# A change to a kernel

A Trainium2 kernel in raw Bass. Each change is traced through the code before it is run; then its result is given, and at the end why.

## The inputs

The reference program's inputs, by name, type and shape:

~~~text
x: float32 [8, 256, 256]
ctx_1024: float32 [8, 256, 256]
mask_BxS2_bk0: bool [8, 256]
mask_BxS2_ff1: float32 [8, 256]
g_xattn: float32 [2]
g_ffn: float32 [2]
L0_xattn_ln_x_w: float32 [256]
L0_xattn_ln_x_b: float32 [256]
L0_xattn_ln_l_w: float32 [256]
L0_xattn_ln_l_b: float32 [256]
L0_xattn_Wq: float32 [256, 512]
L0_xattn_Wkv: float32 [256, 1024]
L0_xattn_q_scale: float32 [64]
L0_xattn_k_scale: float32 [64]
L0_xattn_Wo: float32 [512, 256]
L0_xattn_ln_o_w: float32 [256]
L0_xattn_ln_o_b: float32 [256]
L0_ffn_Wq: float32 [256, 1024]
L0_ffn_bq: float32 [1024]
L0_ffn_Wk: float32 [256, 1024]
L0_ffn_bk: float32 [1024]
L0_ffn_Wv: float32 [256, 1024]
L0_ffn_bv: float32 [1024]
L0_ffn_Wr: float32 [256, 16]
L0_ffn_br: float32 [16]
L0_ffn_Wo: float32 [256, 256]
L0_ffn_bo: float32 [256]
L1_xattn_wq: float32 [256, 256]
L1_xattn_wk: float32 [256, 256]
L1_xattn_wv: float32 [256, 256]
L1_xattn_ln_gamma: float32 [256]
L1_xattn_ln_beta: float32 [256]
L1_xattn_dense_w: float32 [256, 256]
L1_xattn_dense_b: float32 [256]
L1_ffn_gate_w: float32 [256, 8]
L1_ffn_experts: float32 [8, 256, 256]
~~~

## The kernel

This version passes the check below. Parts that the changes do not touch are left out, as marked.

~~~python
from contextlib import ExitStack
import concourse.bass as bass
from concourse import mybir
F32 = mybir.dt.float32
F16 = mybir.dt.float16
I32 = mybir.dt.int32
U32 = mybir.dt.uint32
U8 = mybir.dt.uint8
ALU = mybir.AluOpType
ACT = mybir.ActivationFunctionType
AX = mybir.AxisListType.X
P = 128
B, S, D = 8, 256, 256
NT = S // P
ND = D // P
HA, DH = 8, 64
INNER = HA * DH
KV = 2 * S
KT = KV // P
UNITS = HA * NT
OFF = 1e30
NH_B, NA_B = 16, 4
ROW_B = 7 * DH + 2
BIAS_B = 11 * DH
HC, DC = 16, 16
HP_C = P // DC
E, M = 8, 32
SINKHORN = 8
class Chain:
    def __init__(self, eng, sem):
        self.eng, self.sem, self.base, self.n = eng, sem, 0, 0
    def step(self, ins):
        self.n += 1
        return ins.then_inc(self.sem, 1)
    def wait(self):
        if isinstance(self.base, int) and self.base + self.n <= 0:
            return
        self.eng.wait_ge(self.sem, self.base + self.n)
    def mark(self):
        self.per, self.n = self.n, 0
        return self.per
    def leave(self, base):
        self.base, self.n = 0, base
def need(eng, sem, value):
    if isinstance(value, int) and value <= 0:
        return
    eng.wait_ge(sem, value)
def build(nc, io, stages=4):
    with ExitStack() as ctx:
        def sb(name, shape, dt=F32):
            return ctx.enter_context(nc.sbuf_tensor(name, shape, dt))
        def sem(name):
            return ctx.enter_context(nc.semaphore(name))
        pe_, dve_, act_, pool_ = nc.tensor, nc.vector, nc.scalar, nc.gpsimd
        banks = [ctx.enter_context(nc.psum_tensor(f"bank{i}", [P, 512], F32)) for i in range(8)]
        def bank16(i):
            return banks[i][:, :].bitcast(F16)
        def heads(ap):
            return ap.rearrange("p (h d) -> p h d", d=DH)
        def across(ap, n):
            return ap.unsqueeze(2).broadcast_to([P, ap.shape[1], n])
# ... lines 62 to 174 left out
        att_c = carve([P, NT, D])
        attT_c = carve([P, ND, S])
        y_c = carve([P, NT, D])
        stat_y = sb("stat_y", [P, NT, 6])
# ... lines 179 to 229 left out
        c_kv_ps = sem("c_kv_ps"); c_var = sem("c_var"); c_rstd = sem("c_rstd"); c_qn = sem("c_qn")
        c_kvn = sem("c_kvn"); c_kvg = sem("c_kvg"); c_kvb = sem("c_kvb"); c_kp = sem("c_kp"); c_qT_ps = sem("c_qT_ps")
        c_relu = sem("c_relu"); c_qp = sem("c_qp"); c_qown = sem("c_qown"); c_qown_act = sem("c_qown_act"); c_sum_ps = sem("c_sum_ps"); c_kvm = sem("c_kvm")
        c_num_ps = sem("c_num_ps"); c_att = sem("c_att"); c_aT_ps = sem("c_aT_ps"); c_aT = sem("c_aT")
        c_y_ps = sem("c_y_ps"); c_yvar = sem("c_yvar"); c_yrstd = sem("c_yrstd"); c_yg = sem("c_yg"); c_x = sem("c_x")
# ... lines 235 to 241 left out
        def pool_late(pool, ch):
            def token_rstd(n, wait_for):
                pool.wait_ge(n_var, n + 1)
                ch.step(pool_.tensor_tensor(rstd_n[:, 0, :], mv_n[:, :, 1], eps5[:, :], ALU.add))
                ch.wait()
                pool_.tensor_tensor(rstd_n[:, 1, :], rstd_n[:, 0, :], half[:, :], ALU.pow).then_inc(n_rstd, 1)
# ... lines 248 to 252 left out
            pool.wait_ge(n_h, N16)
            with pool.Fori(0, N16) as i:
                xt = x_all[:, i, :]
                pool_.tensor_tensor(xt, xt, bo_b[:, :], ALU.add).then_inc(b_bias, 1)
# ... lines 257 to 272 left out
            for b in range(2):
                choose(b, b)
            with pool.Fori(1, B // 2) as i:
                for par in range(2):
                    choose(2 * i + par, par)
# ... lines 278 to 281 left out
            pool.wait_ge(c_w_in, 16 * 9)
            for r in range(2):
                ch.step(pool_.tensor_scalar(gated_rows[:, r, :], norm_rows[:, r, :], gates[:, 1:2], 1.0, ALU.mult,
                                            ALU.mult))
            ch.wait()
            pool.wait_ge(n_hT, 2 * N16)
            start = ch.n
            def linear(b, par):
                need(pool, c_q_ps, b - 1)
                need(pool, c_cT_ps, b - 1)
                pool_.tensor_copy(hT[:, par, :, :].unsqueeze(1), hT_all[:, bass.ds(b, 1), :, :])
                pool_.tensor_copy(ctx_b[:, par, :, :], c_all[:, bass.ds(NT * b, NT), :]).then_inc(c_cur, 1)
                need(pool, c_var, b + 1)
                ch.step(pool_.tensor_tensor(rstd_c[:, 1, :], mv_c[:, :, 1], eps6[:, 0:6], ALU.add))
                ch.wait()
                ch.step(pool_.tensor_tensor(rstd_c[:, 0, :], rstd_c[:, 1, :], half[:, 0:6], ALU.pow))
                ch.wait()
                ch.step(pool_.tensor_tensor(rstd_c[:, 1, :], rstd_c[:, 0, :], mv_c[:, :, 0], ALU.mult))
                ch.wait()
                pool_.tensor_tensor(rstd_c[:, 1, :], rstd_c[:, 1, :], minus1[:, 0:6], ALU.mult).then_inc(c_rstd, 1)
                need(pool, c_kvg, b + 1)
                rows4 = norm_rows[:, 1:2, :].broadcast_to([P, 2 * NT, D])
                kv4 = kv_c[:, :, :, :].rearrange("p t w d -> p (t w) d")
                pool_.tensor_tensor(kv4, kv4, rows4, ALU.add).then_inc(c_kvb, 1)
                need(pool, c_yvar, b + 1)
                ch.step(pool_.tensor_tensor(rstd_y[:, 0, :], mv_y[:, :, 1], eps6[:, 0:NT], ALU.add))
                ch.wait()
                pool_.tensor_tensor(rstd_y[:, 1, :], rstd_y[:, 0, :], half[:, 0:NT], ALU.pow).then_inc(c_yrstd, 1)
                need(pool, c_yg, b + 1)
                ch.step(pool_.tensor_tensor(y_c[:, :, :], y_c[:, :, :],
                                            gated_rows[:, 1:2, :].broadcast_to([P, NT, D]), ALU.add))
                ch.wait()
                pool.sem_inc(held_pool, 1)
                xt = x_all[:, bass.ds(NT * b, NT), :]
                pool_.tensor_tensor(xt, xt, y_c[:, :, :], ALU.add).then_inc(c_x, 1)
            for b in range(2):
                linear(b, b)
            per = (ch.n - start) // 2
            with pool.Fori(1, B // 2) as i:
                for par in range(2):
                    ch.base, ch.n = start + per * (2 * i + par), 0
                    linear(2 * i + par, par)
            ch.leave(start + per * B)
            if stages < 4:
                return
            token_rstd(2, c_x)
        def dve_late(dve, ch):
            def hold(semaphore, value):
                dve.wait_ge(semaphore, value)
                if not isinstance(value, int):
                    dve.sem_inc(held, 1)
            def norm_tokens(n, last_x):
                dve.wait_ge(*last_x)
                start = ch.n
                with dve.Fori(0, N16) as i:
                    dve_.bn_stats(stat_n[:, i, :], x_all[:, i, :]).then_inc(dve_steps, 1)
                ch.n = start + N16
                ch.wait()
                for i in range(N16):
                    last = dve_.bn_aggr(mv_n[:, i, :], stat_n[:, i, :])
                last.then_inc(n_var, 1)
                dve.wait_ge(n_rstd, n + 1)
                with dve.Fori(0, N16) as i:
                    dve_.tensor_scalar(h_all[:, i, :], x_all[:, i, :], mv_n[:, i, 0:1], rstd_n[:, 1, bass.ds(i, 1)],
                                       ALU.subtract, ALU.mult).then_inc(n_h, 1)
# ... lines 347 to 367 left out
            def attend(b, par):
# ... lines 369 to 376 left out
                def maximum(j):
                    need(dve, b_s_ps, NA_B * b + j + 1)
                    dve_.tensor_reduce(negmax_b[:, j, :], banks[2 + j % 2][:, :].rearrange("p (t n) -> p t n", n=S),
                                       AX, ALU.max, negate=True).then_inc(b_max, 1)
                def copy_pT(j):
                    need(dve, b_pT_ps, NA_B * b + j + 1)
                    need(dve, b_pv, NA_B * b + j - 1)
                    dve_.tensor_copy(probsT[:, j % 2, :], banks[4 + j % 2][:, :]).then_inc(b_pT[0], 1)
# ... lines 385 to 409 left out
            for b in range(2):
                attend(b, b)
            per = (ch.n - start) // 2
            with dve.Fori(1, B // 2) as i:
                for par in range(2):
                    ch.base, ch.n = start + per * (2 * i + par), 0
                    attend(2 * i + par, par)
            ch.leave(start + per * B)
            if stages < 3:
                return
            norm_tokens(1, (b_x, B))
            dve.wait_ge(consts, 1)
            dve.wait_ge(c_w_in, 16 * 9)
            start = ch.n
            def linear(b):
                need(dve, c_q_ps, b + 1)
                for t in range(NT):
                    ch.step(dve_.bn_stats(stat_c[:, t, :], banks[1][:, D * t:D * t + D]))
                need(dve, c_kv_ps, b + 1)
                for t in range(NT):
                    for w in range(2):
                        ch.step(dve_.bn_stats(stat_c[:, 2 + 2 * t + w, :], banks[2 + t][:, D * w:D * w + D]))
                hold(dve_steps, ch.base + ch.n)
                if not isinstance(b, int) or b:
                    hold(c_kvn, b)
                for i in range(6):
                    last = dve_.bn_aggr(mv_c[:, i, :], stat_c[:, i, :])
                last.then_inc(c_var, 1)
                need(dve, c_rstd, b + 1)
                need(dve, c_qT_ps, b)
                for t in range(NT):
                    last = dve_.tensor_scalar(qn_c[:, t, :], banks[1][:, D * t:D * t + D], mv_c[:, t, 0:1],
                                              rstd_c[:, 0, t:t + 1], ALU.subtract, ALU.mult)
                last.then_inc(c_qn, 1)
                need(dve, c_kvn, b + 1)
                kv4 = kv_c[:, :, :, :].rearrange("p t w d -> p (t w) d")
                dve_.tensor_tensor(kv4, kv4, norm_rows[:, 0:1, :].broadcast_to([P, 2 * NT, D]), ALU.mult)\
                    .then_inc(c_kvg, 1)
                need(dve, c_relu, b + 1)
                dve_.tensor_scalar(qpT_c[:, :, :], qpT_c[:, :, :], 1e-6, None, ALU.add).then_inc(c_qp, 1)
                need(dve, c_qp, b + 1)
                need(dve, c_num_ps, b)
                dve_.tensor_tensor(q_own[:, 0, :, :, :],
                                   qpT_c[:, 0, :].rearrange("p (r n) -> p n r", n=DC).unsqueeze(2)
                                   .broadcast_to([P, DC, HP_C, DC]),
                                   head_cols[:, :].unsqueeze(1).unsqueeze(3).broadcast_to([P, DC, HP_C, DC]),
                                   ALU.mult).then_inc(c_qown, 1)
                need(dve, c_kvb, b + 1)
                need(dve, c_sum_ps, b)
                ch.step(dve_.tensor_scalar(kp_c[:, :, :], kv_c[:, :, 0, :], 0.0, 1e-6, ALU.max, ALU.add))
                ch.wait()
                for t in range(NT):
                    mt = em[:, bass.ds(NT * b + t, 1)]
                    dve_.tensor_scalar(kp_c[:, t, :], kp_c[:, t, :], mt, None, ALU.mult)
                    last = dve_.tensor_scalar(v_ones[:, t, :, 0:P],
                                              kv_c[:, t, 1, :].rearrange("p (a n) -> p a n", n=P), mt, None, ALU.mult)
                last.then_inc(c_kp, 1)
                need(dve, c_sum_ps, b + 1)
                need(dve, c_num_ps, b)
                for dt in range(ND):
                    ch.step(dve_.tensor_tensor(kv_own[:, dt, :], banks[5][:, S * dt:S * dt + P], head_block[:, :],
                                               ALU.mult))
                ch.wait()
                for dt in range(ND):
                    dve_.tensor_reduce(kv_block[:, dt, 0:DC], kv_own[:, dt, :].rearrange("p (h e) -> p e h", e=DC), AX,
                                       ALU.add)
                    last = dve_.tensor_copy(kv_block[:, dt, DC:DC + 1], banks[5][:, S * dt + P:S * dt + P + 1])
                last.then_inc(c_kvm, 1)
                need(dve, c_num_ps, b + 1)
                for dt in range(ND):
                    num = banks[6 + dt][:, 0:DC * (DC + 1)].rearrange("p (n e) -> p n e", e=DC + 1)
                    ch.step(dve_.tensor_scalar(den_c[:, dt, :], num[:, :, DC], 1e-6, None, ALU.add))
                ch.wait()
                ch.step(dve_.reciprocal(den_c[:, :, :], den_c[:, :, :]))
                ch.wait()
                need(dve, c_aT_ps, b)
                for dt in range(ND):
                    num = banks[6 + dt][:, 0:DC * (DC + 1)].rearrange("p (n e) -> p n e", e=DC + 1)
                    last = dve_.tensor_tensor(att_c[:, dt, :].rearrange("p (n e) -> p n e", e=DC), num[:, :, 0:DC],
                                              across(den_c[:, dt, :], DC), ALU.mult)
                last.then_inc(c_att, 1)
                need(dve, c_y_ps, b + 1)
                need(dve, c_x, b)
                ch.step(dve_.tensor_tensor(y_c[:, :, :], banks[5][:, :].rearrange("p (t n) -> p t n", n=D),
                                           norm_rows[:, 2:3, :].broadcast_to([P, NT, D]), ALU.add))
                ch.wait()
                for t in range(NT):
                    ch.step(dve_.bn_stats(stat_y[:, t, :], y_c[:, t, :]))
                hold(dve_steps, ch.base + ch.n)
                for t in range(NT):
                    last = dve_.bn_aggr(mv_y[:, t, :], stat_y[:, t, :])
                last.then_inc(c_yvar, 1)
                need(dve, c_yrstd, b + 1)
                for t in range(NT):
                    ch.step(dve_.tensor_scalar(y_c[:, t, :], y_c[:, t, :], mv_y[:, t, 0:1], rstd_y[:, 1, t:t + 1],
                                               ALU.subtract, ALU.mult))
                ch.wait()
                dve_.tensor_tensor(y_c[:, :, :], y_c[:, :, :], gated_rows[:, 0:1, :].broadcast_to([P, NT, D]),
                                   ALU.mult).then_inc(c_yg, 1)
            linear(0)
            per = ch.n - start
            with dve.Fori(1, B) as b:
                ch.base, ch.n = start + per * b, 0
                linear(b)
            ch.leave(start + per * B)
            if stages < 4:
                return
            norm_tokens(2, (c_x, B))
            dve.wait_ge(e_logit_ps, 1)
            flat = gate_e[:, :, :, :].rearrange("p t b e -> p (t b) e")
            dve_.tensor_scalar(gate_e[:, :, :, :].rearrange("p t b e -> p (t b e)"), banks[0][:, 0:N16 * E], 1e-6, None,
# ... lines 521 to 534 left out
            sinkhorn(0)
            per = ch.n - start
            with dve.Fori(1, SINKHORN) as i:
                ch.base, ch.n = start + per * i, 0
                sinkhorn(i)
            ch.leave(start + per * SINKHORN)
            dve.wait_ge(e_gT_ps, 1)
            ch.step(dve_.tensor_copy(gateT[:, :], banks[2][0:B * E, 0:S]))
# ... lines 543 to 590 left out
        def act_late(act):
            def copy_hT(n, sums):
                for b in range(B):
                    act.wait_ge(n_ps, B * n + b + 1)
                    for dt in range(ND):
                        extra = dict(accum_out=h_sum[:, dt, b:b + 1]) if sums else {}
                        act_.activation(hT_all[:, b, dt, :], banks[b][:, S * dt:S * dt + S], ACT.Copy, **extra)\
                            .then_inc(n_hT, 1)
            copy_hT(0, True)
            def attend(b, par):
                def high(j):
                    need(act, b_qk_ps, NA_B * b + j + 1)
                    w, bank = head_w[:, par, j, :], banks[j % 2]
                    act_.activation(q_high[:, j, :], bank[:, 0:S], ACT.Identity, bias=w[:, BIAS_B:BIAS_B + 1])
                    act_.activation(k_both[:, j, :], bank[:, S:2 * S], ACT.Identity,
                                    bias=w[:, BIAS_B + 1:BIAS_B + 2]).then_inc(b_hi, 1)
                def exps(j):
                    need(act, b_max, NA_B * b + j + 1)
                    need(act, b_pT_ps, NA_B * b + j - 1)
                    for t in range(NT):
                        last = act_.activation(probs[:, j % 2, S * t:S * t + S], banks[2 + j % 2][:, S * t:S * t + S],
                                               ACT.Exp, bias=negmax_b[:, j, t:t + 1], scale=1.0,
                                               accum_out=rowsum_b[:, t, j:j + 1])
                    last.then_inc(b_ex, 1)
                def copy_pT(j):
                    need(act, b_pT_ps, NA_B * b + j + 1)
                    need(act, b_pv, NA_B * b + j - 1)
                    act_.activation(probsT[:, j % 2, :], banks[4 + j % 2][:, :], ACT.Copy).then_inc(b_pT[1], 1)
                high(0)
                high(1)
                need(act, b_v_ps, b + 1)
                act_.activation(v_b[:, :, :], banks[6][:, :].rearrange("p (t n) -> p t n", t=NT), ACT.Copy)\
                    .then_inc(b_v, 1)
                high(2)
# ... lines 625 to 631 left out
                need(act, b_oT_ps, b + 1)
                act_.activation(oT_b[:, :, :], banks[6][:, :].rearrange("p (k n) -> p k n", n=S), ACT.Copy)\
                    .then_inc(b_oT, 1)
            for b in range(2):
                attend(b, b)
            with act.Fori(1, B // 2) as i:
                for par in range(2):
                    attend(2 * i + par, par)
            if stages < 3:
                return
            copy_hT(1, False)
            def linear(b):
                need(act, c_cT_ps, b + 1)
                act_.activation(ctxT[:, :, :], banks[0][:, :].rearrange("p (k n) -> p k n", n=S), ACT.Copy)\
                    .then_inc(c_cT, 1)
                need(act, c_rstd, b + 1)
                need(act, c_kp, b)
                for t in range(NT):
                    for w in range(2):
                        i = 2 + 2 * t + w
                        last = act_.activation(kv_c[:, t, w, :], banks[2 + t][:, D * w:D * w + D], ACT.Identity,
                                               bias=rstd_c[:, 1, i:i + 1], scale=rstd_c[:, 0, i:i + 1])
                last.then_inc(c_kvn, 1)
                need(act, c_qT_ps, b + 1)
                need(act, c_num_ps, b)
                for dt in range(ND):
                    last = act_.activation(qpT_c[:, dt, :], banks[4][:, S * dt:S * dt + S], ACT.Relu,
                                           bias=norm_cols[:, 1, dt:dt + 1], scale=norm_cols[:, 0, dt:dt + 1])
                last.then_inc(c_relu, 1)
                need(act, c_qp, b + 1)
                for h in range(HP_C):
                    last = act_.activation(q_own[:, 1, :, h, :], qpT_c[:, 1, :].rearrange("p (r n) -> p n r", n=DC),
                                           ACT.Copy, scale=head_cols[:, h:h + 1])
                last.then_inc(c_qown_act, 1)
                need(act, c_aT_ps, b + 1)
                act_.activation(attT_c[:, :, :], banks[4][:, :].rearrange("p (k n) -> p k n", n=S), ACT.Copy)\
                    .then_inc(c_aT, 1)
            act.wait_ge(c_w_in, 16 * 9)
            linear(0)
            with act.Fori(1, B) as b:
                linear(b)
            if stages < 4:
                return
            copy_hT(2, False)
            for b in range(B):
                act.wait_ge(e_xg_ps, b + 1)
                act_.activation(xgT[:, :, :, b, :], banks[b % 2][:, :].rearrange("p (a e m) -> p a e m", a=ND, m=M),
                                ACT.Copy).then_inc(e_xg, 1)
            for e in range(1, E, 2):
                act.wait_ge(e_yT_ps, e + 1)
                act_.activation(yT[:, :, :, e, :], banks[4 + e % 4][:, :].rearrange("p (a b m) -> p a b m", a=ND, m=M),
                                ACT.Copy).then_inc(e_yT[1], 1)
            for b in range(B):
                act.wait_ge(e_y_ps, b + 1)
                if b >= 2:
                    act.wait_ge(e_o_ps, b - 1)
                for half_e in range(2):
                    g = 2 * b + half_e
                    last = act_.activation(y_e[:, b % 2, half_e, :], banks[b % 2][:, D * half_e:D * half_e + D],
                                           ACT.Copy, scale=slot_cols[:, 1, g:g + 1])
                last.then_inc(e_y, 1)
        def pe_late(pe):
            def transposes_h(n, waits):
                for semaphore, value in waits:
                    pe.wait_ge(semaphore, value)
                for b in range(B):
                    pe.wait_ge(n_h, N16 * n + NT * b + NT)
                    for dt in range(ND):
                        for t in range(NT):
                            last = pe_.transpose(banks[b][:, S * dt + P * t:S * dt + P * t + P],
                                                 h_all[:, NT * b + t, P * dt:P * dt + P], ident[:, :])
                    last.then_inc(n_ps, 1)
# ... lines 704 to 787 left out
            for b in range(2):
                attend(b, b)
            with pe.Fori(1, B // 2) as i:
                for par in range(2):
                    attend(2 * i + par, par)
            if stages < 3:
                return
            transposes_h(1, [])
            pe.wait_ge(n_hT, 2 * N16)
            pe.wait_ge(c_w_in, 16 * 9)
            pe.wait_ge(consts, 1)
            def linear(b, par):
                need(pe, c_cur, b + 1)
                for k in range(ND):
                    for t in range(NT):
                        last = pe_.transpose(banks[0][:, S * k + P * t:S * k + P * t + P],
                                             ctx_b[:, par, t, P * k:P * k + P], ident[:, :])
                last.then_inc(c_cT_ps, 1)
                for t in range(NT):
                    for k in range(ND):
                        last = pe_.matmul(banks[1][:, D * t:D * t + D], hT[:, par, k, P * t:P * t + P],
                                          w_c[:, 0, k, :], start=k == 0, stop=k == ND - 1)
                last.then_inc(c_q_ps, 1)
                need(pe, c_cT, b + 1)
                for t in range(NT):
                    for k in range(ND):
                        last = pe_.matmul(banks[2 + t][:, :], ctxT[:, k, P * t:P * t + P], w_c[:, 1:3, k, :],
                                          start=k == 0, stop=k == ND - 1)
                last.then_inc(c_kv_ps, 1)
                need(pe, c_qn, b + 1)
                for k in range(ND):
                    for t in range(NT):
                        last = pe_.transpose(banks[4][:, S * k + P * t:S * k + P * t + P],
                                             qn_c[:, t, P * k:P * k + P], ident[:, :])
                last.then_inc(c_qT_ps, 1)
                need(pe, c_kp, b + 1)
                need(pe, c_yvar, b)
                for dt in range(ND):
                    for t in range(NT):
                        last = pe_.matmul(banks[5][:, S * dt:S * dt + P + 1], kp_c[:, t, P * dt:P * dt + P],
                                          v_ones[:, t, dt, :], start=t == 0, stop=t == NT - 1)
                last.then_inc(c_sum_ps, 1)
                need(pe, c_qown, b + 1)
                need(pe, c_qown_act, b + 1)
                need(pe, c_kvm, b + 1)
                for dt in range(ND):
                    for n in range(DC):
                        at = (DC + 1) * n
                        last = pe_.matmul(banks[6 + dt][:, at:at + DC + 1], q_own[:, dt, n, :, :],
                                          kv_block[:, dt, :], start=True, stop=True)
                last.then_inc(c_num_ps, 1)
                need(pe, c_att, b + 1)
                for k in range(ND):
                    for t in range(NT):
                        last = pe_.transpose(banks[4][:, S * k + P * t:S * k + P * t + P],
                                             att_c[:, t, P * k:P * k + P], ident[:, :])
                last.then_inc(c_aT_ps, 1)
                need(pe, c_aT, b + 1)
                for t in range(NT):
                    for k in range(ND):
                        last = pe_.matmul(banks[5][:, D * t:D * t + D], attT_c[:, k, P * t:P * t + P],
                                          dense_c[:, k, :], start=k == 0, stop=k == ND - 1)
                last.then_inc(c_y_ps, 1)
            for b in range(2):
                linear(b, b)
            with pe.Fori(1, B // 2) as i:
                for par in range(2):
                    linear(2 * i + par, par)
            if stages < 4:
                return
            transposes_h(2, [])
            pe.wait_ge(n_hT, 3 * N16)
            pe.wait_ge(e_in, 32)
            for b in range(B):
# ... lines 862 to 867 left out
            def column_sums(i):
                need(pe, e_gate, i + 1)
                for t in range(NT):
                    last = pe_.matmul(banks[1][:, 0:B * E], ones[:, :], gate_e[:, t, :, :], start=t == 0,
                                      stop=t == NT - 1)
                last.then_inc(e_col_ps, 1)
            column_sums(0)
            with pe.Fori(1, SINKHORN) as i:
                column_sums(i)
            pe.wait_ge(e_gate, SINKHORN + 1)
# ... lines 878 to 885 left out
            for g in range(4):
                n = B * E // 4
                last = pe_.matmul(banks[4 + g][:, :], ones16[:, :], spread16[:, n * g:n * g + n, :], start=True,
                                  stop=True)
            last.then_inc(e_rows_ps, 1)
            for b in range(B):
# ... lines 892 to 911 left out
            def slots_by_row(b):
                if b >= 2:
                    pe.wait_ge(e_y, b - 1)
                for half_e in range(2):
                    for f in range(ND):
                        last = pe_.transpose(banks[b % 2][:, D * half_e + P * f:D * half_e + P * f + P],
                                             yT[:, f, b, 4 * half_e:4 * half_e + 4, :], ident[:, :])
                last.then_inc(e_y_ps, 1)
# ... lines 920 to 980 left out
        def _(pool):
# ... lines 982 to 991 left out
            ch.step(pool_.memset(head_cols[:, :], 1.0))
            ch.step(pool_.iota(token_row[:, :], [[1, S]], base=0, channel_multiplier=0,
                               allow_small_or_imprecise_dtypes=True))
            ch.step(pool_.iota(token_col[:, :], [[P, NT]], base=0, channel_multiplier=1,
                               allow_small_or_imprecise_dtypes=True))
            ch.step(pool_.iota(slot_key[:, :, :], [[1, E], [E, M]], base=1, channel_multiplier=0,
                               allow_small_or_imprecise_dtypes=True))
            ch.wait()
            blocks = head_block[:, :].rearrange("p (h c) -> p h c", c=DC)
            for view, inner in ((blocks, [[0, DC]]), (head_cols[:, :], [])):
                for base, sign in ((0, 1), (DC - 1, -1)):
                    ch.step(pool_.affine_select(out=view, in_=view, compare_op=ALU.is_ge, fill=0.0, base=base,
                                                pattern=[[-sign * DC, HP_C]] + inner, channel_multiplier=sign))
# ... lines 1005 to 1014 left out
            start = ch.n
            def rstd(b):
                need(pool, a_var, b + 1)
                need(pool, a_xn, b)
                ch.step(pool_.tensor_tensor(tiny_a[:, 0, :], mv_a[:, :, 1], eps5[:, 0:KT], ALU.add))
                ch.wait()
                ch.step(pool_.tensor_tensor(rstd_a[:, :], tiny_a[:, 0, :], half[:, 0:KT], ALU.pow))
                ch.wait()
                lat, t = rstd_a[:, NT:KT], tiny_a[:, 1, NT:KT]
                ch.step(pool_.tensor_tensor(t, lat, lat, ALU.mult))
                ch.wait()
                ch.step(pool_.tensor_tensor(t, t, mv_a[:, NT:KT, 1], ALU.mult))
                ch.wait()
                ch.step(pool_.tensor_tensor(t, t, eps5[:, 0:NT], ALU.add))
                ch.wait()
                ch.step(pool_.tensor_tensor(t, t, half[:, 0:NT], ALU.pow))
                ch.wait()
                pool_.tensor_tensor(lat, lat, t, ALU.mult).then_inc(a_rstd, 1)
            def norms(b, i):
                need(pool, a_ss, 6 * b + i + 1)
                pool_.tensor_tensor(rnorm[:, i, :], sumsq[:, i, :], half[:, 0:HA], ALU.pow).then_inc(a_rn, 1)
            def low(b, i):
                need(pool, a_hi, 6 * b + i + 1)
                dst = kk16[:, i, :, :] if i < KT else qq16[:, i - KT, :, :]
                pool_.tensor_tensor(dst[:, :, DH:2 * DH], heads(normed[:, i % 2, :]), dst[:, :, 0:DH],
                                    ALU.subtract).then_inc(a_lo, 1)
            def out_rstd(b, qt):
                need(pool, a_ovar, NT * b + qt + 1)
                ch.step(pool_.tensor_tensor(rstd_o[:, 0:1], mv_o[:, 1:2], eps5[:, 0:1], ALU.add))
                ch.wait()
                pool_.tensor_tensor(rstd_o[:, 1:2], rstd_o[:, 0:1], half[:, 0:1], ALU.pow).then_inc(a_orstd, 1)
            def residual(b, qt):
                need(pool, a_y, NT * b + qt + 1)
                ch.step(pool_.tensor_tensor(y_a[:, :], y_a[:, :], ln_o[:, 0, :], ALU.mult))
                ch.wait()
                ch.step(pool_.tensor_tensor(y_a[:, :], y_a[:, :], ln_o[:, 1, :], ALU.add))
                ch.wait()
                pool.sem_inc(held_pool, 1)
                xt = x_all[:, NT * b + qt, :]
                pool_.tensor_tensor(xt, xt, y_a[:, :], ALU.add).then_inc(a_x, 1)
# ... lines 1055 to 1074 left out
        def _(dve):
# ... lines 1076 to 1080 left out
            def hold(semaphore, value):
                if isinstance(value, int) and value <= 0:
                    return
                dve.wait_ge(semaphore, value)
                if not isinstance(value, int):
                    dve.sem_inc(held, 1)
            def token_tile(b, t):
                return c_all[:, NT * b + t, :] if t < NT else x_all[:, NT * b + t - NT, :]
            def stats(b):
                for t in range(KT):
                    ch.step(dve_.bn_stats(stat_a[:, t, :], token_tile(b, t)))
                hold(dve_steps, ch.base + ch.n)
                hold(a_xn, b)
                for t in range(KT):
                    last = dve_.bn_aggr(mv_a[:, t, :], stat_a[:, t, :])
                last.then_inc(a_var, 1)
            def norm(b):
                need(dve, a_rstd, b + 1)
                need(dve, a_xT_ps, ND * b)
                for t in range(KT):
                    last = dve_.tensor_scalar(xn_a[:, t, :], token_tile(b, t), mv_a[:, t, 0:1], rstd_a[:, t:t + 1],
                                              ALU.subtract, ALU.mult)
                last.then_inc(a_xn, 1)
            def head_sums(b, i):
                need(dve, a_sq, 6 * b + i + 1)
                ch.step(dve_.tensor_reduce(sumsq[:, i, :], heads(square[:, i % 2, :]), AX, ALU.add))
                ch.wait()
                dve_.tensor_scalar(sumsq[:, i, :], sumsq[:, i, :], 1e-24, None, ALU.max).then_inc(a_ss, 1)
# ... lines 1109 to 1118 left out
            def transposed(b, j):
                need(dve, a_kqT_ps, 8 * b + j + 1)
                if j < KT:
                    dst, src = kT16[:, :, P * j:P * j + P], j
                else:
                    qt, v = divmod(j - KT, 2)
                    dst, src = qT16[:, v, :, P * qt:P * qt + P], (4 + v if qt == 0 else v)
                dve_.tensor_copy(dst, bank16(src).rearrange("p (h n) -> p h n", h=HA)).then_inc(a_kqT, 1)
            def maximum(b, u):
                need(dve, a_ex, UNITS * b + u - 1)
                hold(a_s_ps, UNITS * b + u + 1)
                dve_.tensor_tensor_reduce(out=scores[:, u % 2, :], in0=banks[2 + u % 2][:, :], in1=mask_row[:, :],
                                          scale=-8.0, scalar=3e38, op0=ALU.add, op1=ALU.min,
                                          accum_out=negmax[:, u:u + 1]).then_inc(a_max, 1)
            def copy_pT(b, u):
                need(dve, a_pT_ps, UNITS * b + u + 1)
                need(dve, a_pv, UNITS * b + u - 1)
                dve_.tensor_copy(probsT[:, u % 2, :], banks[4 + u % 2][:, :]).then_inc(a_pT[0], 1)
            def divide(b, qt):
                need(dve, a_pv, UNITS * b + HA * (qt + 1))
                ch.step(dve_.reciprocal(recip_a[:, :], rowsum[:, HA * qt:HA * qt + HA]))
                ch.wait()
                need(dve, a_oT_ps, NT * b + qt)
                dve_.tensor_tensor(heads(o_a[:, :]), heads(banks[6 + qt][:, :]), across(recip_a[:, :], DH),
                                   ALU.mult).then_inc(a_on, 1)
            def out_stats(b, qt):
                need(dve, a_wo_ps, NT * b + qt + 1)
                ch.step(dve_.bn_stats(stat_o[:, :], banks[1][:, 0:D]))
                hold(dve_steps, ch.base + ch.n)
                dve_.bn_aggr(mv_o[:, :], stat_o[:, :]).then_inc(a_ovar, 1)
            def out_norm(b, qt):
                need(dve, a_orstd, NT * b + qt + 1)
                need(dve, a_x, NT * b + qt)
                dve_.tensor_scalar(y_a[:, :], banks[1][:, 0:D], mv_o[:, 0:1], rstd_o[:, 1:2], ALU.subtract,
                                   ALU.mult).then_inc(a_y, 1)
# ... lines 1154 to 1196 left out
        def _(act):
            def row(ap):
                return ap.unsqueeze(0).broadcast_to([P, ap.shape[0]])
# ... lines 1200 to 1208 left out
            act.wait_ge(small_in, SMALL * 16)
            act_.activation(gates[:, :], gates[:, :], ACT.Tanh).then_inc(gates_ready, 1)
            def copy_xT(b):
                for dt in range(ND):
# ... lines 1213 to 1218 left out
            def squares(b, i):
                need(act, a_kq_ps, 6 * b + i + 1)
                need(act, a_ss, 6 * b + i - 1)
                act_.activation(square[:, i % 2, :], banks[i][:, :], ACT.Square).then_inc(a_sq, 1)
            def high(b, i):
                need(act, a_kn, 6 * b + i + 1)
                n = heads(normed[:, i % 2, :])
                if i < KT:
                    act_.activation(kk16[:, i, :, 0:DH], n, ACT.Copy).then_inc(a_hi, 1)
                else:
                    q = qq16[:, i - KT, :, :]
                    act_.activation(q[:, :, 0:DH], n, ACT.Copy)
                    act_.activation(q[:, :, 2 * DH:3 * DH], n, ACT.Copy).then_inc(a_hi, 1)
            def copy_v(b, t):
                need(act, a_v_ps, KT * b + t + 1)
                act_.activation(v_a[:, t, :], banks[6 + t % 2][:, :], ACT.Copy).then_inc(a_v, 1)
            def exps(b, u):
                need(act, a_max, UNITS * b + u + 1)
                need(act, a_pT_ps, UNITS * b + u - 1)
                act_.activation(probs[:, u % 2, :], scores[:, u % 2, :], ACT.Exp, bias=negmax[:, u:u + 1], scale=-1.0,
                                accum_out=rowsum[:, u:u + 1]).then_inc(a_ex, 1)
            def copy_pT(b, u):
                need(act, a_pT_ps, UNITS * b + u + 1)
                need(act, a_pv, UNITS * b + u - 1)
                act_.activation(probsT[:, u % 2, :], banks[4 + u % 2][:, :], ACT.Copy).then_inc(a_pT[1], 1)
            def copy_oT(b, qt):
                need(act, a_oT_ps, NT * b + qt + 1)
                need(act, a_wo_ps, NT * b + qt)
                act_.activation(oT_a[:, :, :], banks[0][:, :].rearrange("p (k n) -> p k n", n=P), ACT.Copy)\
                    .then_inc(a_oT, 1)
# ... lines 1249 to 1273 left out
        def _(pe):
            def transposes_x(b):
                need(pe, a_xn, b + 1)
                need(pe, a_on, NT * b)
                for dt in range(ND):
# ... lines 1279 to 1281 left out
                    last.then_inc(a_xT_ps, 1)
            def project(bank, t, w, done):
                for k in range(ND):
                    last = pe_.matmul(banks[bank][:, :], xT_a[:, k, P * t:P * t + P], w[:, k, :], start=k == 0,
                                      stop=k == ND - 1)
                last.then_inc(done, 1)
# ... lines 1288 to 1301 left out
            def project_v(b, t):
                need(pe, a_v, KT * b + t - 1)
                project(6 + t % 2, t, wkv_a[:, :, INNER:], a_v_ps)
# ... lines 1305 to 1348 left out
            def transposes_o(b, qt):
                need(pe, a_on, NT * b + qt + 1)
                for k in range(INNER // P):
                    last = pe_.transpose(banks[0][:, P * k:P * k + P], o_a[:, P * k:P * k + P], ident[:, :])
                last.then_inc(a_oT_ps, 1)
            def out_project(b, qt):
                need(pe, a_oT, NT * b + qt + 1)
                need(pe, a_y, NT * b + qt)
                for k in range(INNER // P):
                    last = pe_.matmul(banks[1][:, 0:D], oT_a[:, k, :], wo_a[:, k, :], start=k == 0,
                                      stop=k == INNER // P - 1)
                last.then_inc(a_wo_ps, 1)
# ... lines 1361 to 1395 left out
SMALL = 8
def kernel(**inputs):
# ... lines 1398 to 1411 left out
    for name, value in laid.items():
        a = np.ascontiguousarray(value)
        arrays[f"in_{name}"] = a
        io[name] = nc.dram_tensor(f"in_{name}", a.shape, mybir.dt.from_np(a.dtype), kind="ExternalInput").ap()
    io["out"] = nc.dram_tensor("out_0", (B, S, D), F32, kind="ExternalOutput").ap()
# ... lines 1417 to 1419 left out
~~~

## The check

Each version is built for the chip and then run in the instruction-level simulator with its race detector on. The run must end, and the outputs must be finite and agree with the reference within bounds. A version can fail by a data race, a semaphore race, a deadlock, NaN or inf, wrong values, a read of memory that it has not written, or a refusal by the build. The simulator fills memory that was never written with NaN and refuses most reads of bytes that still belong to an earlier tile. The race detector takes semaphore waits and drains, with what follows from them, as order. Queue order serves between TensorE's matmuls and transposes, except in the row-tile case below; on another engine it does not order a compute instruction's write after an earlier compute instruction's read, whatever the distance. It also counts as data races, when nothing orders them, two engines on one PSUM bank and 32-partition quadrant, reads included; two matmuls from different row tiles of one tiling mode into one bank and quadrant; and two Pool instructions in which different Q7 cores both read or both write the same 16 partitions, the cores being counted from each operand's start partition. A wait on an engine's compute instruction covers its earlier compute instructions. Most reads of SBUF or PSUM bytes last written under another tensor's name are refused, padding included.

## Change 1, to the kernel above

~~~diff
--- before.py
+++ after.py
@@ -285,12 +285,12 @@
                                             ALU.mult))
             ch.wait()
             pool.wait_ge(n_hT, 2 * N16)
-            start = ch.n
-            def linear(b, par):
+            def current(b, par):
                 need(pool, c_q_ps, b - 1)
                 need(pool, c_cT_ps, b - 1)
                 pool_.tensor_copy(hT[:, par, :, :].unsqueeze(1), hT_all[:, bass.ds(b, 1), :, :])
                 pool_.tensor_copy(ctx_b[:, par, :, :], c_all[:, bass.ds(NT * b, NT), :]).then_inc(c_cur, 1)
+            def rstd(b):
                 need(pool, c_var, b + 1)
                 ch.step(pool_.tensor_tensor(rstd_c[:, 1, :], mv_c[:, :, 1], eps6[:, 0:6], ALU.add))
                 ch.wait()
@@ -299,14 +299,17 @@
                 ch.step(pool_.tensor_tensor(rstd_c[:, 1, :], rstd_c[:, 0, :], mv_c[:, :, 0], ALU.mult))
                 ch.wait()
                 pool_.tensor_tensor(rstd_c[:, 1, :], rstd_c[:, 1, :], minus1[:, 0:6], ALU.mult).then_inc(c_rstd, 1)
+            def add_beta(b):
                 need(pool, c_kvg, b + 1)
                 rows4 = norm_rows[:, 1:2, :].broadcast_to([P, 2 * NT, D])
                 kv4 = kv_c[:, :, :, :].rearrange("p t w d -> p (t w) d")
                 pool_.tensor_tensor(kv4, kv4, rows4, ALU.add).then_inc(c_kvb, 1)
+            def out_rstd(b):
                 need(pool, c_yvar, b + 1)
                 ch.step(pool_.tensor_tensor(rstd_y[:, 0, :], mv_y[:, :, 1], eps6[:, 0:NT], ALU.add))
                 ch.wait()
                 pool_.tensor_tensor(rstd_y[:, 1, :], rstd_y[:, 0, :], half[:, 0:NT], ALU.pow).then_inc(c_yrstd, 1)
+            def residual(b):
                 need(pool, c_yg, b + 1)
                 ch.step(pool_.tensor_tensor(y_c[:, :, :], y_c[:, :, :],
                                             gated_rows[:, 1:2, :].broadcast_to([P, NT, D]), ALU.add))
@@ -314,14 +317,26 @@
                 pool.sem_inc(held_pool, 1)
                 xt = x_all[:, bass.ds(NT * b, NT), :]
                 pool_.tensor_tensor(xt, xt, y_c[:, :, :], ALU.add).then_inc(c_x, 1)
-            for b in range(2):
-                linear(b, b)
-            per = (ch.n - start) // 2
-            with pool.Fori(1, B // 2) as i:
+            def turn(i, par, first=True, second=True, third=True):
+                if first:
+                    current(i + 2, par)
+                if second:
+                    add_beta(i + 1)
+                if first:
+                    rstd(i + 2)
+                if third:
+                    out_rstd(i)
+                    residual(i)
+            turn(-2, 0, second=False, third=False)
+            turn(-1, 1, third=False)
+            fore, per = ch.n, 5
+            with pool.Fori(0, B // 2 - 1) as i:
                 for par in range(2):
-                    ch.base, ch.n = start + per * (2 * i + par), 0
-                    linear(2 * i + par, par)
-            ch.leave(start + per * B)
+                    ch.base, ch.n = fore + per * (2 * i + par), 0
+                    turn(2 * i + par, par)
+            ch.leave(fore + per * (B - 2))
+            turn(B - 2, 0, first=False)
+            turn(B - 1, 1, first=False, second=False)
             if stages < 4:
                 return
             token_rstd(2, c_x)
@@ -420,8 +435,7 @@
             norm_tokens(1, (b_x, B))
             dve.wait_ge(consts, 1)
             dve.wait_ge(c_w_in, 16 * 9)
-            start = ch.n
-            def linear(b):
+            def stats(b):
                 need(dve, c_q_ps, b + 1)
                 for t in range(NT):
                     ch.step(dve_.bn_stats(stat_c[:, t, :], banks[1][:, D * t:D * t + D]))
@@ -435,16 +449,19 @@
                 for i in range(6):
                     last = dve_.bn_aggr(mv_c[:, i, :], stat_c[:, i, :])
                 last.then_inc(c_var, 1)
+            def norm_q(b):
                 need(dve, c_rstd, b + 1)
                 need(dve, c_qT_ps, b)
                 for t in range(NT):
                     last = dve_.tensor_scalar(qn_c[:, t, :], banks[1][:, D * t:D * t + D], mv_c[:, t, 0:1],
                                               rstd_c[:, 0, t:t + 1], ALU.subtract, ALU.mult)
                 last.then_inc(c_qn, 1)
+            def times_gamma(b):
                 need(dve, c_kvn, b + 1)
                 kv4 = kv_c[:, :, :, :].rearrange("p t w d -> p (t w) d")
                 dve_.tensor_tensor(kv4, kv4, norm_rows[:, 0:1, :].broadcast_to([P, 2 * NT, D]), ALU.mult)\
                     .then_inc(c_kvg, 1)
+            def own_queries(b):
                 need(dve, c_relu, b + 1)
                 dve_.tensor_scalar(qpT_c[:, :, :], qpT_c[:, :, :], 1e-6, None, ALU.add).then_inc(c_qp, 1)
                 need(dve, c_qp, b + 1)
@@ -454,6 +471,7 @@
                                    .broadcast_to([P, DC, HP_C, DC]),
                                    head_cols[:, :].unsqueeze(1).unsqueeze(3).broadcast_to([P, DC, HP_C, DC]),
                                    ALU.mult).then_inc(c_qown, 1)
+            def keys_values(b):
                 need(dve, c_kvb, b + 1)
                 need(dve, c_sum_ps, b)
                 ch.step(dve_.tensor_scalar(kp_c[:, :, :], kv_c[:, :, 0, :], 0.0, 1e-6, ALU.max, ALU.add))
@@ -464,6 +482,7 @@
                     last = dve_.tensor_scalar(v_ones[:, t, :, 0:P],
                                               kv_c[:, t, 1, :].rearrange("p (a n) -> p a n", n=P), mt, None, ALU.mult)
                 last.then_inc(c_kp, 1)
+            def own_sums(b):
                 need(dve, c_sum_ps, b + 1)
                 need(dve, c_num_ps, b)
                 for dt in range(ND):
@@ -475,6 +494,7 @@
                                        ALU.add)
                     last = dve_.tensor_copy(kv_block[:, dt, DC:DC + 1], banks[5][:, S * dt + P:S * dt + P + 1])
                 last.then_inc(c_kvm, 1)
+            def divide(b):
                 need(dve, c_num_ps, b + 1)
                 for dt in range(ND):
                     num = banks[6 + dt][:, 0:DC * (DC + 1)].rearrange("p (n e) -> p n e", e=DC + 1)
@@ -488,6 +508,7 @@
                     last = dve_.tensor_tensor(att_c[:, dt, :].rearrange("p (n e) -> p n e", e=DC), num[:, :, 0:DC],
                                               across(den_c[:, dt, :], DC), ALU.mult)
                 last.then_inc(c_att, 1)
+            def out_stats(b):
                 need(dve, c_y_ps, b + 1)
                 need(dve, c_x, b)
                 ch.step(dve_.tensor_tensor(y_c[:, :, :], banks[5][:, :].rearrange("p (t n) -> p t n", n=D),
@@ -499,6 +520,7 @@
                 for t in range(NT):
                     last = dve_.bn_aggr(mv_y[:, t, :], stat_y[:, t, :])
                 last.then_inc(c_yvar, 1)
+            def out_norm(b):
                 need(dve, c_yrstd, b + 1)
                 for t in range(NT):
                     ch.step(dve_.tensor_scalar(y_c[:, t, :], y_c[:, t, :], mv_y[:, t, 0:1], rstd_y[:, 1, t:t + 1],
@@ -506,12 +528,35 @@
                 ch.wait()
                 dve_.tensor_tensor(y_c[:, :, :], y_c[:, :, :], gated_rows[:, 0:1, :].broadcast_to([P, NT, D]),
                                    ALU.mult).then_inc(c_yg, 1)
-            linear(0)
-            per = ch.n - start
-            with dve.Fori(1, B) as b:
-                ch.base, ch.n = start + per * b, 0
-                linear(b)
-            ch.leave(start + per * B)
+            def turn(i, first=True, second=True, third=True):
+                if second:
+                    norm_q(i + 1)
+                if third:
+                    divide(i)
+                if second:
+                    times_gamma(i + 1)
+                if first:
+                    stats(i + 2)
+                if second:
+                    own_queries(i + 1)
+                if third:
+                    out_stats(i)
+                if second:
+                    keys_values(i + 1)
+                if third:
+                    out_norm(i)
+                if second:
+                    own_sums(i + 1)
+            turn(-2, second=False, third=False)
+            turn(-1, third=False)
+            fore, per = ch.n, 17
+            with dve.Fori(0, B - 2) as i:
+                ch.base, ch.n = fore + per * i, 0
+                turn(i)
+                assert ch.n == per
+            ch.leave(fore + per * (B - 2))
+            turn(B - 2, first=False)
+            turn(B - 1, first=False, second=False)
             if stages < 4:
                 return
             norm_tokens(2, (c_x, B))
@@ -640,10 +685,11 @@
             if stages < 3:
                 return
             copy_hT(1, False)
-            def linear(b):
+            def copy_ctxT(b):
                 need(act, c_cT_ps, b + 1)
                 act_.activation(ctxT[:, :, :], banks[0][:, :].rearrange("p (k n) -> p k n", n=S), ACT.Copy)\
                     .then_inc(c_cT, 1)
+            def norm_kv(b):
                 need(act, c_rstd, b + 1)
                 need(act, c_kp, b)
                 for t in range(NT):
@@ -652,24 +698,40 @@
                         last = act_.activation(kv_c[:, t, w, :], banks[2 + t][:, D * w:D * w + D], ACT.Identity,
                                                bias=rstd_c[:, 1, i:i + 1], scale=rstd_c[:, 0, i:i + 1])
                 last.then_inc(c_kvn, 1)
+            def relu(b):
                 need(act, c_qT_ps, b + 1)
                 need(act, c_num_ps, b)
                 for dt in range(ND):
                     last = act_.activation(qpT_c[:, dt, :], banks[4][:, S * dt:S * dt + S], ACT.Relu,
                                            bias=norm_cols[:, 1, dt:dt + 1], scale=norm_cols[:, 0, dt:dt + 1])
                 last.then_inc(c_relu, 1)
+            def own_queries(b):
                 need(act, c_qp, b + 1)
                 for h in range(HP_C):
                     last = act_.activation(q_own[:, 1, :, h, :], qpT_c[:, 1, :].rearrange("p (r n) -> p n r", n=DC),
                                            ACT.Copy, scale=head_cols[:, h:h + 1])
                 last.then_inc(c_qown_act, 1)
+            def copy_attT(b):
                 need(act, c_aT_ps, b + 1)
-                act_.activation(attT_c[:, :, :], banks[4][:, :].rearrange("p (k n) -> p k n", n=S), ACT.Copy)\
+                act_.activation(attT_c[:, :, :], banks[5][:, :].rearrange("p (k n) -> p k n", n=S), ACT.Copy)\
                     .then_inc(c_aT, 1)
+            def turn(i, first=True, second=True, third=True):
+                if second:
+                    norm_kv(i + 1)
+                    relu(i + 1)
+                if third:
+                    copy_attT(i)
+                if first:
+                    copy_ctxT(i + 2)
+                if second:
+                    own_queries(i + 1)
             act.wait_ge(c_w_in, 16 * 9)
-            linear(0)
-            with act.Fori(1, B) as b:
-                linear(b)
+            turn(-2, second=False, third=False)
+            turn(-1, third=False)
+            with act.Fori(0, B - 2) as i:
+                turn(i)
+            turn(B - 2, first=False)
+            turn(B - 1, first=False, second=False)
             if stages < 4:
                 return
             copy_hT(2, False)
@@ -796,7 +858,7 @@
             pe.wait_ge(n_hT, 2 * N16)
             pe.wait_ge(c_w_in, 16 * 9)
             pe.wait_ge(consts, 1)
-            def linear(b, par):
+            def project(b, par):
                 need(pe, c_cur, b + 1)
                 for k in range(ND):
                     for t in range(NT):
@@ -809,17 +871,21 @@
                                           w_c[:, 0, k, :], start=k == 0, stop=k == ND - 1)
                 last.then_inc(c_q_ps, 1)
                 need(pe, c_cT, b + 1)
+                need(pe, c_kvn, b)
                 for t in range(NT):
                     for k in range(ND):
                         last = pe_.matmul(banks[2 + t][:, :], ctxT[:, k, P * t:P * t + P], w_c[:, 1:3, k, :],
                                           start=k == 0, stop=k == ND - 1)
                 last.then_inc(c_kv_ps, 1)
+            def transposes_q(b):
                 need(pe, c_qn, b + 1)
+                need(pe, c_relu, b)
                 for k in range(ND):
                     for t in range(NT):
                         last = pe_.transpose(banks[4][:, S * k + P * t:S * k + P * t + P],
                                              qn_c[:, t, P * k:P * k + P], ident[:, :])
                 last.then_inc(c_qT_ps, 1)
+            def keys_by_values(b):
                 need(pe, c_kp, b + 1)
                 need(pe, c_yvar, b)
                 for dt in range(ND):
@@ -827,6 +893,7 @@
                         last = pe_.matmul(banks[5][:, S * dt:S * dt + P + 1], kp_c[:, t, P * dt:P * dt + P],
                                           v_ones[:, t, dt, :], start=t == 0, stop=t == NT - 1)
                 last.then_inc(c_sum_ps, 1)
+            def numerators(b):
                 need(pe, c_qown, b + 1)
                 need(pe, c_qown_act, b + 1)
                 need(pe, c_kvm, b + 1)
@@ -836,23 +903,40 @@
                         last = pe_.matmul(banks[6 + dt][:, at:at + DC + 1], q_own[:, dt, n, :, :],
                                           kv_block[:, dt, :], start=True, stop=True)
                 last.then_inc(c_num_ps, 1)
+            def transposes_att(b):
                 need(pe, c_att, b + 1)
                 for k in range(ND):
                     for t in range(NT):
-                        last = pe_.transpose(banks[4][:, S * k + P * t:S * k + P * t + P],
+                        last = pe_.transpose(banks[5][:, S * k + P * t:S * k + P * t + P],
                                              att_c[:, t, P * k:P * k + P], ident[:, :])
                 last.then_inc(c_aT_ps, 1)
+            def out_project(b):
                 need(pe, c_aT, b + 1)
                 for t in range(NT):
                     for k in range(ND):
                         last = pe_.matmul(banks[5][:, D * t:D * t + D], attT_c[:, k, P * t:P * t + P],
                                           dense_c[:, k, :], start=k == 0, stop=k == ND - 1)
                 last.then_inc(c_y_ps, 1)
-            for b in range(2):
-                linear(b, b)
-            with pe.Fori(1, B // 2) as i:
+            def turn(i, par, first=True, second=True, third=True):
+                if third:
+                    numerators(i)
+                if second:
+                    transposes_q(i + 1)
+                if third:
+                    transposes_att(i)
+                if first:
+                    project(i + 2, par)
+                if third:
+                    out_project(i)
+                if second:
+                    keys_by_values(i + 1)
+            turn(-2, 0, second=False, third=False)
+            turn(-1, 1, third=False)
+            with pe.Fori(0, B // 2 - 1) as i:
                 for par in range(2):
-                    linear(2 * i + par, par)
+                    turn(2 * i + par, par)
+            turn(B - 2, 0, first=False)
+            turn(B - 1, 1, first=False, second=False)
             if stages < 4:
                 return
             transposes_h(2, [])
~~~

### Trace

1. Hunks in order. Pool: `linear` split into `current`, `rstd`, `add_beta`, `out_rstd`, `residual`, and `turn(i)` runs them for batches i+2, i+1, i; `per` = 5. DVE: nine parts, `turn(i)`, `per` = 17. ACT: five parts; `copy_attT` reads `banks[5]` instead of `banks[4]`. PE: six parts; `project` gains `need(pe, c_kvn, b)`, `transposes_q` gains `need(pe, c_relu, b)`, `transposes_att` writes `banks[5]`. No buffer is added or resized, and no semaphore is new.

2. Trip counts. PE and Pool: turns -2, -1, then `Fori(0, B // 2 - 1)` = 3 trips × 2 = turns 0..5, then 6 and 7. DVE and ACT: -2, -1, `Fori(0, B - 2)` = 0..5, then 6, 7. `first` covers batches 0..7 (turns -2..5), `second` 0..7 (turns -1..6), `third` 0..7. Parity: `project(2*i+par+2, par)` matches b mod 2. All four agree.

3. Step counts. DVE: `stats` 2+4=6, `divide` 2+1=3, `out_stats` 1+2=3, `keys_values` 1, `out_norm` 2, `own_sums` 2: total 17, as asserted. Pool: `rstd` 3, `out_rstd` 1, `residual` 1: total 5. `leave(fore + per * (B - 2))` is six turns' worth, and the epilogue counts on in integers.

4. Can the prologue block? Turn -2: `current(0)` gives c_cur 1, PE transposes, `copy_ctxT(0)` gives c_cT 1, PE finishes q and kv, `stats(0)` gives c_var 1, `rstd(0)` gives c_rstd 1. Turn -1: DVE `norm_q(0)` gives c_qn 1; PE `transposes_q(0)`; ACT `norm_kv(0)` (c_kp 0 skipped), `relu(0)`, `copy_ctxT(1)`. PE `project(1)` wants c_cur 2, c_cT 2 and c_kvn 1, all ahead in their queues. DVE `stats(1)` holds on c_kvn 1, met. Then `own_queries(0)`, `add_beta(0)` after c_kvg 1, `keys_values(0)`, `keys_by_values(0)` with c_yvar 0 skipped, `own_sums(0)`. No cycle.

5. Middle trip i=3. PE `numerators(3)` wants c_qown 4, c_qown_act 4, c_kvm 4, from turn 2. `transposes_q(4)` wants c_qn 5 (DVE's first part) and c_relu 4 (turn 2). `transposes_att(3)` wants c_att 4. ACT: `norm_kv(4)`, `relu(4)` on c_qT_ps 5 and c_num_ps 4, `copy_attT(3)`, `copy_ctxT(5)`; `project(5)` wants c_cT 6, and transposes for c_cT_ps 6 precede that wait. `stats(5)` follows, then DVE `own_queries(4)` gives c_qp 5, for which ACT waits only after `copy_ctxT(5)`. `out_project(3)` gives c_y_ps 4, `out_stats(3)` c_yvar 4, `keys_values(4)` c_kp 5, `keys_by_values(4)` wants both. Pool runs `add_beta(4)`, `rstd(5)`, `out_rstd(3)`, `residual(3)`, the order in which DVE produces c_kvg, c_var, c_yvar, c_yg. It runs through.

6. Last trips. Turn 6 omits `first`; `numerators(6)`, `transposes_q(7)`, `keys_by_values(7)` wait for c_kvm 7, c_qn 8, c_kp 8, all produced by second parts. Turn 7 ends with c_x 8, which `norm_tokens(2, (c_x, B))` needs.

7. Does bank 5 now collide? It holds, in order: sums(i), att transposes(i), y(i), sums(i+1). `own_sums(i)` reads end before c_kvm i+1, awaited in `numerators(i)` ahead of `transposes_att(i)`. ACT's read ends before c_aT i+1, awaited by `out_project(i)`. DVE's `out_stats(i)` read ends before c_yvar i+1, and `need(pe, c_yvar, b)` with b=i+1 asks exactly that. The ACT read and the DVE reads are separated by c_kvm on one side and c_y_ps on the other. Groups there each run to their end before another `start`, so the bank-wide clear of written bits described by the Trainium skill's PSUM page harms none.

8. Banks 0 to 4, 6, 7. Bank 4: only `relu(i)` reads, closed by `need(pe, c_relu, b)`. Bank 1: overwritten by `project(i+2)` after c_qn i+2, past `norm_q(i+1)` and, by DVE coverage, `stats(i+1)`. Banks 2, 3: `need(pe, c_kvn, b)` with b=i+2 covers `norm_kv(i+1)`, itself after c_rstd, after c_var. Bank 0: `project(i+1)` already awaited c_cT i+2. Banks 6, 7: `numerators(i+1)` follows `transposes_att(i)`, which awaited c_att i+1.

9. `mv_c` and `rstd_c` now span batches: can `bn_aggr` of i+2 overwrite `mv_c` while `norm_q(i+1)` still reads it? Same-engine order does not serve on DVE. But `stats(i+2)` waits c_q_ps i+3, and PE reaches it after awaiting c_qn i+2. Pool's `rstd(i+2)` writes `rstd_c` after c_var i+3; DVE had held on c_kvn i+2, so ACT's reads are done, and `norm_q(i+1)` is earlier DVE work. Pool's previous write of `rstd_c` returned via c_rstd to DVE. `stat_c` reads by the previous `bn_aggr` were closed by c_var to c_rstd.

10. DVE scratch. `den_c`: `divide(i)` begins after c_num_ps i+1, which follows `transposes_att(i-1)` awaiting c_att i. `kv_own`: c_kvm to c_num_ps i+1, awaited by `own_sums(i+1)`. `att_c`: c_aT_ps i. `y_c`: `need(dve, c_x, b)`. `stat_y`, `mv_y`: c_yrstd and `out_norm`'s `ch.wait()`. `rstd_y`: rewritten after c_yvar, past `out_norm(i-1)`.

11. Operands across engines. `qn_c`: c_qT_ps i+1. `qpT_c` and `q_own`: `relu(i+1)` and both `own_queries(i+1)` come after c_num_ps i+1, and `numerators(i)` had both own counts. `kv_c`: `norm_kv(i+1)` after c_kp i+1. `kp_c`, `v_ones`: c_sum_ps i+1. `kv_block`: c_num_ps i+1. `ctxT`: c_cT_ps i+3 covers the earlier kv matmuls, as matmuls complete in order per the Trainium skill's TensorE page. `attT_c`: c_aT_ps i+1 covers `out_project(i-1)`. `hT`, `ctx_b`: c_q_ps and c_cT_ps b-1.

12. Register waits at zero: at i=0, `divide` asks c_aT_ps ≥ 0 and `out_stats` c_x ≥ 0 through an expression. Such a comparison holds at once, and nothing older needs protecting. `carve` is left out, so whether the carved c-stage buffers (`att_c`, `attT_c`, `y_c` among them) share bytes with each other cannot be seen; no printed line shows an overlap.

13. Weighing: no unordered pair and no cycle turned up. The riskiest new access is PE writing att transposes into bank 5 between DVE's sums and y, closed by `need(pe, c_kvm, b + 1)` before and `need(pe, c_aT, b + 1)` after. Next comes the early rewrite of `mv_c`, closed by c_qn ahead of c_q_ps. The forecast is a pass, with residual risk in hidden aliasing.

Verdict before the run: it passes the check (chance of passing: 86 in 100).

### Result

The version passed the check.

## Why change 1 passed

A near version deadlocked:

~~~text
DeadlockException: Deadlock detected!
simulate(): machine quiescent with 43 timeline(s) still parked — deadlock:
  core 0 I-2020: parked on SemWait { wait: SyncWait { sync_type: semaphore, id: 206, ant_name: Some("c_yrstd"), wait_mode: sem_ge_reg, wait_value: None, wait_reg: Some("DVE_tmp_1934") }, receive_overhead_ns: 7 }
  core 0 I-3004: parked on SemWait { wait: SyncWait { sync_type: semaphore, id: 187, ant_name: Some("c_rstd"), wait_mode: sem_ge_reg, wait_value: None, wait_reg: Some("Activation_tmp_3000") }, receive_overhead_ns: 4 }
[cut]
~~~

From that version to this one:

~~~diff
--- before.py
+++ after.py
@@ -330,5 +330,5 @@
             turn(-2, 0, second=False, third=False)
             turn(-1, 1, third=False)
-            fore, per = ch.n, 6
+            fore, per = ch.n, 5
             with pool.Fori(0, B // 2 - 1) as i:
                 for par in range(2):
~~~

The version holds because the constant in `fore, per = ch.n, 5` equals the Pool steps that one `turn` really takes: three in `rstd`, one in `out_rstd`, one in `residual`. Each trip resets `ch.base` to `fore + per * (2 * i + par)`, and the bare `ch.wait()` trusts that base. DVE has `assert ch.n == per`; no such assert is printed for Pool.

With 6, turn 0 still has base `fore`. Turn 1 has base `fore + 6`. After its first step in `rstd(3)` the semaphore holds fore + 6, yet the wait asks for fore + 7. Pool stops there, so `c_rstd` stays at 3 and `c_yrstd` at 1. ACT's `norm_kv(3)` needs `c_rstd` at 4 and DVE's `out_norm(1)` needs `c_yrstd` at 2. These are the two semaphores on which I-3004 and I-2020 are parked. The Pool wait itself is not in the printed part of the message, and the trip numbers come from the code. The rule, that a wait above every increment that can still come never ends, comes from the code.

Apart from counts, the reuse of bank 5 is kept by `need(pe, c_kvm, b + 1)`, `need(pe, c_aT, b + 1)` and `need(pe, c_yvar, b)`.

On a chip. No chip run of this version is shown, and a pass in the simulator leaves that open.

The trace in hindsight. The forecast was right. Step 3 decided the point that the near version breaks: it counted Pool at 3 + 1 + 1 = 5 and DVE at 17, and both recount correctly. Steps 4 to 6 found no cycle between engines. Steps 7 to 11 closed the bank and buffer reuse with lines that hold on recount.

Step 12 left open whether carved buffers overlap, since `carve` is left out; the pass settles that doubt for the simulator's checks only. The trace did not say what a wrong Pool `per` would do.

To carry over. When a loop body is regrouped into a software pipeline and its per-trip step count is written as a literal, recount the `ch.step` calls of one full turn on each engine. A count that is too high makes a wait in the second turn ask for a value that no one can reach.
